# A change to a kernel

A Trainium2 kernel in raw Bass. Each change is traced through the code before it is run; then its result is given, and at the end why.

## The inputs

From the reference program:

~~~python
kernel_name = 'mk_seq_preln_d1_jaxref_r8_37d413'
~~~

The reference program's inputs, by name, type and shape:

~~~text
L0_attn_x: float32 [16, 256, 128]
L0_attn_W_in: float32 [128, 256]
L0_attn_b_in: float32 [256]
L0_attn_W_gate: float32 [128, 256]
L0_attn_b_gate: float32 [256]
L0_attn_conv_w: float32 [256, 1, 4]
L0_attn_conv_b: float32 [256]
L0_attn_A_log: float32 [256, 16]
L0_attn_D_skip: float32 [256]
L0_attn_W_delta: float32 [256, 256]
L0_attn_b_delta: float32 [256]
L0_attn_W_B: float32 [256, 16]
L0_attn_W_C: float32 [256, 16]
L0_attn_W_out: float32 [256, 128]
L0_attn_b_out: float32 [128]
L0_ffn_Wqkv: float32 [6, 128, 3072]
L0_ffn_q_scale: float32 [6, 64]
L0_ffn_k_scale: float32 [6, 64]
L0_ffn_Wo: float32 [6, 1024, 128]
L0_ffn_ln_g: float32 [6, 128]
L0_ffn_ln_b: float32 [6, 128]
L0_ffn_W1: float32 [6, 128, 682]
L0_ffn_b1: float32 [6, 682]
L0_ffn_W2: float32 [6, 341, 128]
L0_ffn_b2: float32 [6, 128]
~~~

## The kernel

This version passes the check below. Parts that the changes do not touch are left out, as marked.

~~~python
import concourse.bass as bass
from concourse import mybir
from contextlib import ExitStack
BATCH, SEQ, DIM = 16, 256, 128
TOKENS = BATCH * SEQ
P = 128
GROUP = 512
GROUPS = TOKENS // GROUP
SEQ_PER_GROUP = GROUP // SEQ
CHUNKS = SEQ // P
D_INNER, D_STATE, CONV = 256, 16, 4
MT = D_INNER // P
DEPTH, HEADS, HEAD, WINDOW = 6, 16, 64, 32
INNER = HEADS * HEAD
HALF = HEAD // 2
PAIRS = HEADS // 2
HID = int(DIM * 4 * 2 / 3)
HT = [(m * P, min(P, HID - m * P)) for m in range((HID + P - 1) // P)]
NHT = len(HT)
NLN = 4
SPAN = 2 * WINDOW
STEPS = 2
STEP_PAIRS = PAIRS // STEPS
STEP_HEADS = 2 * STEP_PAIRS
UNITS = 4
STEP_COLS = INNER // STEPS
V_BUF = 4
TS_BUF = 4
LAYER = BATCH * UNITS
# ... lines 30 to 32 left out
LAG_STAGE, LAG_MEAN, LAG_VAR, LAG_NORMED = 17, 19, 21, 22
# ... lines 34 to 36 left out
def layer_slots(e, body):
    for k in range(TURN):
        body(0, k)
    with e.Fori(0, DEPTH - 1) as l:
        for k in range(TURN, TURN + LAYER):
            body(l, k)
    for k in range(TURN, max(FINAL) + 1):
        body(DEPTH - 1, k)
# ... lines 45 to 71 left out
def build(nc, t, out):
# ... lines 73 to 75 left out
    with ctx:
# ... lines 77 to 83 left out
        def item(e, s, n):
            e.wait_ge(s[0], n + (1 + s[1]))
        def slot(e, s, n):
            e.wait_ge(s[0], n + 1)
# ... lines 88 to 90 left out
        ds = bass.ds
        x1T = sb("x1T", [P, TOKENS])
        xT = sb("xT", [P, TOKENS])
# ... lines 94 to 96 left out
        meanw = sb("meanw", [P, P])
        mask = sb("mask", [P, 2 * SPAN], bf16)
        base_q = sb("base_q", [P, CHUNKS, 2, HEAD])
        base_k = sb("base_k", [P, CHUNKS, 2, HEAD])
        tab_q = sb("tab_q", [P, CHUNKS, 2, HEAD])
        tab_k = sb("tab_k", [P, CHUNKS, 2, HEAD])
        scale_q = sb("scale_q", [P, DEPTH, HEAD])
        scale_k = sb("scale_k", [P, DEPTH, HEAD])
# ... lines 105 to 112 left out
        xs = [sb(f"xs{u}", [P, SEQ]) for u in range(2)]
# ... lines 114 to 125 left out
        def cut(cols):
            a = arena[:, at[0]:at[0] + cols]
            at[0] += cols
            assert at[0] <= ARENA, at[0]
            return a
        kT = [cut(PAIRS * (WINDOW + SEQ)).rearrange("p (a t) -> p a t", a=PAIRS) for _ in range(2)]
        vs = [cut(CHUNKS * STEP_COLS).rearrange("p (c n) -> p c n", c=CHUNKS) for _ in range(V_BUF)]
        prob = [cut(2 * STEP_HEADS * SPAN).rearrange("p (h t) -> p h t", t=SPAN) for _ in range(2)]
        ts = [cut(INNER).rearrange("p (h e) -> p h e", h=HEADS) for _ in range(TS_BUF)]
        ffn_at = at[0]
        xc, sq2, rstd = ([cut(GROUP)] for _ in range(3))
        attention_at = at[0]
        qT = [cut(PAIRS * SEQ).rearrange("p (a t) -> p a t", a=PAIRS) for _ in range(2)]
        vn = [cut(CHUNKS * STEP_COLS).rearrange("p (c n) -> p c n", c=CHUNKS) for _ in range(V_BUF)]
        probT = cut(STEP_HEADS * P).rearrange("p (h a t) -> p h a t", h=2, a=STEP_PAIRS)
        oT = cut(STEP_PAIRS * SEQ).rearrange("p (a t) -> p a t", a=STEP_PAIRS)
        sq = [cut(INNER) for _ in range(2)]
        tu = cut(2 * INNER).rearrange("p (s h e) -> p s h e", s=2, h=HEADS)
# ... lines 144 to 146 left out
        for buffers in (xc, sq2, rstd):
            buffers += [cut(GROUP) for _ in range(NLN - 1)]
        xtok = [tu.rearrange("p s h e -> p (s h e)")[:, GROUP * u:GROUP * u + GROUP].rearrange("p (c f) -> p c f", f=DIM) for u in range(2)]
        fin = [sq[0][:, GROUP * u:GROUP * u + GROUP] for u in range(2)]
        at[0] = 0
# ... lines 152 to 163 stand in the diff
        sel = cut(2 * D_STATE * P // 2).bitcast(bf16).rearrange("p (n m) -> p n m", n=2 * D_STATE)
        assert at[0] <= ffn_at
        at[0] = ffn_at
        cacc, zabs, zexp, zpos, delta, dx, gated = ([cut(GROUP) for _ in range(MT)] for _ in range(7))
        zlog = zexp
        dbx = [cut(GROUP) for _ in range(NH_BUF)]
        hst = [cut(GROUP) for _ in range(NHC)]
        c_sb = [x.rearrange("p s t -> p (s t)")[:, 0:GROUP] for x in xz]
        PAD = SEQ + CONV - 1
        xz_of = [xz, [arena[:, ffn_at + 14 * GROUP + m * SEQ_PER_GROUP * PAD:ffn_at + 14 * GROUP + (m + 1) * SEQ_PER_GROUP * PAD]
                      .rearrange("p (s t) -> p s t", s=SEQ_PER_GROUP) for m in range(MT)]]
        cacc_of = [cacc, hst[0:MT]]
        hc = cacc + [cut(GROUP) for _ in range(NHC - MT)]
        r1 = cut(GROUP)
        r2 = cut(GROUP)
        bc_parts = cut(GROUP // 2).bitcast(bf16)
# ... lines 180 to 185 stand in the diff
        TRB = ctx.enter_context(nc.psum_tensor("trb", [P, 512], f32))
        SC = ctx.enter_context(nc.psum_tensor("sc", [P, 2 * 512], f32))
        OB = ctx.enter_context(nc.psum_tensor("ob", [P, 2 * 512], f32))
        bank = [QK[:, 0:512], QK[:, 512:1024], VOB[:, :], TRB[:, :], SC[:, 0:512], SC[:, 512:1024], OB[:, 0:512], OB[:, 512:1024]]
        dA = [bank[2][:, :], bank[3][:, :]]
        const_in = sem("const_in")
        lpar_in = sem("lpar_in")
# ... lines 193 to 235 left out
        y_step = sem("y_step", NHC)
# ... lines 237 to 239 left out
        mo_used = sem("mo_used", 1)
# ... lines 241 to 243 left out
        p_var = sem("p_var")
        p_log = sem("p_log", 1)
        p_rstd = sem("p_rstd")
        p_out = sem("p_out", 1)
# ... lines 248 to 251 left out
        tabs_done = sem("tabs_done")
        lpar_done = sem("lpar_done")
        xs_ready = sem("xs_ready")
# ... lines 255 to 265 left out
        vproj_done = sem("vproj_done", 2 * UNITS)
# ... lines 267 to 286 left out
        y_done = sem("y_done", 1)
        x_next = sem("x_next", GROUPS)
        f_sum = sem("f_sum")
        f_turned = sem("f_turned", 2)
        f_ready = sem("f_ready", 2)
# ... lines 292 to 297 stand in the diff
        SKIP = {5: 0, 7: 1}
        BC = {10: 0, 11: 1}
        Z_ABS, Z_POS, Z_EXP, Z_LOG = range(4)
        PIECES = {5: ((Z_ABS, 0),), 9: ((Z_POS, 0), (Z_EXP, 0)), 11: ((Z_LOG, 0), (Z_ABS, 1)), 13: ((Z_POS, 1), (Z_EXP, 1))}
        SQUARE_AT, ROOT_AT = 5, 7
        PAIR = 2 * MT - 1
        PRODUCTS = D_STATE // 2 * PAIR + 1
        KEPT = D_STATE // 2 - 1
        def products(n):
            return n // 2 * PAIR + (PAIR if n % 2 else MT) + (1 if n == D_STATE - 1 else 0)
# ... lines 308 to 312 left out
        def group_loop(e, first, last, body):
            with e.Fori(first, last) as i:
# ... lines 315 to 319 left out
        def _(sp):
# ... lines 321 to 349 left out
            with nc.allow_non_contiguous_dma("small parameters, once"):
                for dst, src in vectors:
                    sp.dma_start(dst, src.rearrange("l p -> p l")).then_inc(lpar_in[0], 16)
                for dst, src in ((scale_q, t["L0_ffn_q_scale"]), (scale_k, t["L0_ffn_k_scale"])):
                    sp.dma_start(dst[:], src.unsqueeze(0).to_broadcast([P, DEPTH, HEAD])).then_inc(lpar_in[0], 16)
            def load_qkv(l, n):
                cols = slice(n * INNER, n * INNER + INNER)
                sp.dma_start(wqkv[:, cols], t["L0_ffn_Wqkv"][ds(l, 1), :, cols].rearrange("o p n -> p (o n)")).then_inc(wqkv_in[n][0], 16)
            def load_wo(l):
                sp.dma_start(wo[:], t["L0_ffn_Wo"][ds(l, 1), :, :].rearrange("o (a p) n -> p (o a) n", p=P)).then_inc(wo_in[0], 16)
            def load_w1(l):
                sp.dma_start(w1[:], t["L0_ffn_W1"][ds(l, 1), :, :].rearrange("o p n -> p (o n)")).then_inc(w1_in[0], 16)
            def load_w2(l):
# ... lines 363 to 365 left out
                sp.dma_start(w2[0:hn, NHT - 1:NHT, :], t["L0_ffn_W2"][ds(l, 1), h0:HID, :].rearrange("o p n -> p o n")).then_inc(w2_in[0], 16)
# ... lines 367 to 409 left out
        N_LPAR = 16 * (3 + 2 * NHT + 2)
        @block.gpsimd
        def _(pool):
# ... lines 413 to 417 left out
            for u in range(2):
                nc.gpsimd.memset(hid_last[u][:], 0.0)
                nc.gpsimd.memset(xs[u][:, 0:1], 0.0)
            nc.gpsimd.memset(xs2[:, :, 0:1], 0.0)
            for m in range(MT):
                nc.gpsimd.memset(xz_of[1][m][:, :, 0:CONV - 1], 0.0)
                last = nc.gpsimd.memset(xz[m][:, :, 0:CONV - 1], 0.0)
            last.then_inc(cleared[0], 1)
            def scan_group(g):
                for n in range(D_STATE):
                    if n % 2 and n < D_STATE - 1:
# ... lines 429 to 431 left out
                        item(pool, scan_done, g * (D_STATE * MT) + (k - NH_BUF)) if k >= NH_BUF else None
                        nc.gpsimd.tensor_tensor(dbx[k % NH_BUF], dx[MT - 1], b_sb, ALU.mult).then_inc(dbx_pool[0], 1)
                    item(pool, c_kept, g * D_STATE + n)
                    for m in range(MT):
                        k = n * MT + m
                        item(pool, scan_done, g * (D_STATE * MT) + k)
                        slot(pool, y_step, g * (D_STATE * MT) + k)
# ... lines 439 to 445 stand in the diff
                last = nc.gpsimd.memset(vs[n][0:WINDOW, 0, :], 0.0)
            last.then_inc(cleared[0], 1)
            def add_halves(U, B, u, c, j):
                slot(pool, tr_done, U * 2 + 1)
                for h in range(2):
# ... lines 451 to 453 left out
            def scale(U, B, u, c, j):
                item(pool, summed, U * 2 + 1)
                pool.wait_ge(r_done[0], U + 1)
                for h in range(2):
                    part = ts[c * 2 + j][:, 8 * h:8 * h + 8, :]
                    nc.gpsimd.tensor_tensor(part, part, rnorm[j][:, 8 * h:8 * h + 8].unsqueeze(2).to_broadcast([P, 8, HEAD]), ALU.mult) \
                        .then_inc(scaled[0], 1)
            def normalise(s, B, u, j, n):
                pool.wait_ge(rinv_ready[0], s + 1)
                for h in range(2):
                    part = prob[n % 2][:, STEP_HEADS * h:STEP_HEADS * h + STEP_HEADS, :]
                    nc.gpsimd.tensor_tensor(part, part, rinv[n % 2][:, STEP_HEADS * h:STEP_HEADS * h + STEP_HEADS].unsqueeze(2)
                                            .to_broadcast([P, STEP_HEADS, SPAN]), ALU.mult).then_inc(normed[0], 1)
# ... lines 467 to 476 left out
        def _(act_e):
            A = nc.scalar.activation
# ... lines 479 to 481 left out
            def norms_of(g0):
                for u in range(NLN):
                    item(act_e, ln_xc, g0 + u)
                    A(sq2[u], xc[u], ACT.Square).then_inc(ln_sq[0], 1)
                for u in range(NLN):
                    item(act_e, ln_var, g0 + u)
                    slot(act_e, ln_out, g0 + u)
                    A(rstd[u], bank[NLN + u][:], ACT.Ln, bias=eps[:, 0:1]).then_inc(ln_log[0], 1)
                    item(act_e, ln_log, g0 + u)
                    A(rstd[u], rstd[u], ACT.Exp, scale=-0.5).then_inc(ln_rstd[0], 1)
            group_loop(act_e, 0, GROUPS // NLN, lambda i: norms_of(i * NLN))
            def open_conv(g, u, first=False):
                for m in range(MT):
                    item(act_e, in_done, g * (2 * MT) + m)
                    slot(act_e, conv_done, g * MT + m)
                    A(xz_of[u][m][:, :, CONV - 1:], bank[m].rearrange("p (s t) -> p s t", t=SEQ), ACT.Identity,
                      bias=mpar[:, m, B_IN:B_IN + 1]).then_inc(in_used[m][0], 1)
                for m in range(MT):
# ... lines 500 to 502 left out
                    A(cacc_of[u][m].rearrange("p (s t) -> p s t", t=SEQ), xz_of[u][m][:, :, CONV - 1:], ACT.Identity,
                      scale=conv_w[:, m, CONV - 1:CONV], bias=mpar[:, m, CONV_B:CONV_B + 1]).then_inc(conv_open[0], 1)
# ... lines 505 to 508 left out
            def close_conv(g, u):
                for m in range(MT):
                    item(act_e, conv_done, g * MT + m)
                    A(act[m][:, ds(g * GROUP, GROUP)], cacc_of[u][m], ACT.Silu).then_inc(act_done[0], 1)
            act_e.wait_ge(const_in[0], N_CONST)
            A(a_neg, a_neg, ACT.Exp).then_inc(a_done[0], 1)
# ... lines 515 to 524 left out
            def prepare(g, piece, m):
                if piece == Z_ABS:
                    item(act_e, d_done, g * MT + m)
                    A(zabs[m], bank[6 + m][:], ACT.Abs, bias=mpar[:, m, B_DELTA:B_DELTA + 1]).then_inc(z_abs[0], 1)
                elif piece == Z_POS:
                    A(zpos[m], bank[6 + m][:], ACT.Relu, bias=mpar[:, m, B_DELTA:B_DELTA + 1]).then_inc(z_pos[0], 1)
                elif piece == Z_EXP:
                    item(act_e, z_abs, g * MT + m)
                    A(zexp[m], zabs[m], ACT.Exp, scale=-1.0).then_inc(z_exp[0], 1)
                else:
                    item(act_e, z_exp, g * MT + m)
                    A(zlog[m], zexp[m], ACT.Ln, bias=1.0).then_inc(z_log[0], 1)
            def split(g):
                item(act_e, bc_done, g)
                A(bc_parts, bank[6][:], ACT.Copy).then_inc(bc_step[0], 1)
                item(act_e, bc_step, g * 4 + 1)
# ... lines 541 to 552 stand in the diff
            def scan_group(g, first, last):
                def decay(n, m):
                    k = n * MT + m
                    if n == 0:
                        item(act_e, delta_done, g * MT + m)
                    act_e.wait_ge(scan_done[0], g * (D_STATE * MT) + (k + 1))
                    d3 = delta[m].rearrange("p (s t) -> p s t", t=SEQ)
                    a3 = dA[k % NDA].rearrange("p (s t) -> p s t", t=SEQ)
                    A(a3[:, :, 1:], d3[:, :, 1:], ACT.Exp, scale=a_neg[:, m, n:n + 1]).then_inc(dA_done[0], 1)
                def keep_b(n):
                    item(act_e, dbx_done, g * PRODUCTS + (products(n) - 1))
                    slot(act_e, dbx_pool, g * KEPT + n // 2)
                    A(b_sb, bank[0][:], ACT.Copy).then_inc(b_kept[0], 1)
                def keep_c(n):
                    item(act_e, c_ready, g * D_STATE + n)
                    slot(act_e, hc0_done, g * D_STATE + n)
                    slot(act_e, hc1_done, g * D_STATE + n)
                    A(c_sb[n % 2], bank[1][:], ACT.Copy).then_inc(c_kept[0], 1)
# ... lines 571 to 574 left out
                for n in range(1, D_STATE, 2):
                    decay(n, 1)
                    if n < D_STATE - 1:
                        keep_b(n)
                    keep_c(n)
                    if n + 1 < D_STATE:
                        decay(n + 1, 0)
# ... lines 582 to 587 stand in the diff
                            root_of(g + -1)
                        decay(n + 1, 1)
                        keep_c(n + 1)
                        decay(n + 2, 0)
                if not last:
                    prepare(g + 1, Z_LOG, 1)
                    split(g + 1)
            item(act_e, a_done, 1)
            for piece in (Z_ABS, Z_POS, Z_EXP, Z_LOG):
                for m in range(MT):
                    prepare(0, piece, m)
# ... lines 599 to 606 stand in the diff
                    cols = slice(512 * h, 512 * h + 512)
                    act_e.wait_ge(proj_done[0], U * 2 + h + 1)
                    A(sq[j][:, cols], QK[:, cols], ACT.Square).then_inc(sq_ready[0], 1)
            def norms(U, B, u, c, j):
                act_e.wait_ge(ssqc_ready[0], U + 1)
                A(lnv[j][:], ssqc[j][:], ACT.Ln, scale=LN_SCALE).then_inc(ln_done[0], 1)
                act_e.wait_ge(ln_done[0], U + 1)
                slot(act_e, scaled, U * 2 + 1)
                A(rnorm[j][:], lnv[j][:], ACT.Exp, scale=-0.5).then_inc(r_done[0], 1)
            def turned(U, B, u, c, j, h):
                if h == 0:
                    slot(act_e, s_done, B * STEPS + 1)
                item(act_e, tr_done, U * 2 + h)
                at_col = c * P + (WINDOW if j else 0)
                A((qT, kT)[j][u][:, 4 * h:4 * h + 4, at_col:at_col + P], TRB.rearrange("p (a t) -> p a t", a=4), ACT.Copy) \
                    .then_inc(tr_evac[0], 1)
            def v_evac(V, n, c):
                item(act_e, vproj_done, V)
                if c == 0:
                    slot(act_e, pv_done, n[0])
                A(vn[n[1] % V_BUF][:, c, :], VOB[:, :], ACT.Copy).then_inc(v_ready[0], 1)
            def exps(s, B, u, j, n):
                item(act_e, sub_done, s)
                A(prob[n % 2], prob[n % 2], ACT.Exp).then_inc(exp_done[0], 1)
            def probs_evac(s, B, u, j, n):
                for h in range(2):
                    item(act_e, pt_done, s * 2 + h)
                    A(probT[:, h], OB[:, 512 * h:512 * h + 512].rearrange("p (a t) -> p a t", a=STEP_PAIRS), ACT.Copy).then_inc(pt_evac[0], 1)
            def out_evac(s, B, u, j, n):
                item(act_e, pv_done, s)
                slot(act_e, wo_done, s)
# ... lines 638 to 649 stand in the diff
                A(xs2[0:64], x3[0:64], ACT.Copy)
                A(xs2[64:P, :, 1:SEQ], x3[64:P, :, 0:SEQ - 1], ACT.Copy).then_inc(ln_in[0], 1)
            def gelu(group, n, m, done, col):
                h0, hn = HT[m]
                act_e.wait_ge(up_done[0], n * (2 * NHT) + done + 1)
                if m == 0:
                    slot(act_e, y_done, n)
                A(gl(group, m)[0:hn], SC[0:hn, col:col + 512], ACT.Gelu, bias=lpar[0:hn, 3 + NHT + m:4 + NHT + m]).then_inc(gelu_done[0], 1)
            def layer_slot(l, k):
# ... lines 659 to 662 left out
                drain = isinstance(l, int) and l == DEPTH - 1 and k >= LAYER - PER_GROUP + LAG_UP[0]
# ... lines 664 to 674 left out
                if at_:
                    item(act_e, ln_xc, at_[1] + GROUPS)
                    A(sq2[0], xc[0], ACT.Square).then_inc(ln_sq[0], 1)
                at_ = group_at(l, k, LAG_VAR)
                if at_:
                    item(act_e, ln_var, at_[1] + GROUPS)
                    item(act_e, ln_out, at_[1] + (GROUPS - 1))
                    A(rstd[0], bank[2][:], ACT.Ln, bias=eps[:, 0:1]).then_inc(ln_log[0], 1)
                    item(act_e, ln_log, at_[1] + GROUPS)
                    A(rstd[0], rstd[0], ACT.Exp, scale=-0.5).then_inc(ln_rstd[0], 1)
# ... lines 685 to 700 left out
                if k % UNITS == 2:
                    at_ = unit_at(l, k, -2)
                    if at_:
                        stage_x(at_[1], at_[2], (k + 2) // UNITS % BATCH, l + (k + 2) // LAYER)
# ... lines 705 to 712 left out
            def with_final(l, k):
                layer_slot(l, k)
                g = final_at(l, k)
                if g is not None:
                    item(act_e, f_turned, g)
                    if g < 2:
                        item(act_e, summed, LAST_UNIT * 2 + 1)
# ... lines 720 to 729 stand in the diff
            give_credits(dve, [p_out, ln_xc, ln_out, dbx_done, scan_done, mo_used,
                               ssq_done, roped, sub_done, x_next, conv_done])
            for g in range(GROUPS):
                item(dve, x_turned, g)
                V.tensor_copy(x1T[:, g * GROUP:(g + 1) * GROUP], bank[g][:]).then_inc(x_kept[0], 1)
            def plain_norm(g0, dst):
                def body(i):
                    for u in range(NLN):
                        item(dve, ln_mean, i * NLN + (g0 + u))
                        slot(dve, ln_out, i * NLN + (g0 + u))
                        V.tensor_tensor(xc[u], x1T[:, ds((i * NLN + u) * GROUP, GROUP)], bank[u][:], ALU.subtract).then_inc(ln_xc[0], 1)
                    for u in range(NLN):
                        item(dve, ln_rstd, i * NLN + (g0 + u))
                        V.tensor_tensor(dst[:, ds((i * NLN + u) * GROUP, GROUP)], xc[u], rstd[u], ALU.mult).then_inc(ln_out[0], 1)
# ... lines 744 to 748 left out
            V.tensor_scalar(a_neg, a_neg, -1.0, None, ALU.mult).then_inc(a_done[0], 1)
            dve.wait_ge(ident_in[0], 16)
            for m in range(MT):
                V.tensor_scalar(skip[m], ident[:], mpar[:, m, D_SK:D_SK + 1], None, ALU.mult).then_inc(skip_made[0], 1)
# ... lines 753 to 766 left out
            steps = D_STATE * MT
            def inputs(g):
                cols = ds(g * GROUP, GROUP)
                item(dve, bc_step, g * 4)
                V.tensor_tensor(r1, bank[6][:], bc_parts, ALU.subtract).then_inc(bc_step[0], 1)
                for m in range(MT):
                    item(dve, z_log, g * MT + m)
                    item(dve, z_pos, g * MT + m)
                    V.tensor_tensor(delta[m], zpos[m], zlog[m], ALU.add).then_inc(delta_done[0], 1)
                item(dve, bc_step, g * 4 + 2)
                V.tensor_tensor(r2[0:32], r1[0:32], bc_parts[0:32], ALU.subtract).then_inc(bc_step[0], 1)
                for m in range(MT):
                    item(dve, delta_done, g * MT + m)
                    V.tensor_tensor(dx[m], delta[m], act[m][:, cols], ALU.mult).then_inc(dx_done[0], 1)
            def gate(g):
                cols = ds(g * GROUP, GROUP)
                slot(dve, mo_done, g)
# ... lines 784 to 789 stand in the diff
                V.scalar_tensor_tensor(out=x1T[:, cols], in0=bank[7][:], scalar=mpar[:, 0, B_OUT:B_OUT + 1], in1=x1T[:, cols],
                                       op0=ALU.add, op1=ALU.add).then_inc(mo_used[0], 1)
            def products_of(g, n, halves):
                item(dve, b_ready, g * D_STATE + n)
                for m in halves:
# ... lines 795 to 799 left out
                    V.tensor_tensor(dbx[k % NH_BUF], dx[m], bank[0][:], ALU.mult).then_inc(dbx_done[0], 1)
            def scan_of(g, n, m):
                k = n * MT + m
                item(dve, dA_done, g * steps + k)
                if n % 2 and m and n < D_STATE - 1:
                    item(dve, dbx_pool, g * KEPT + n // 2)
                else:
                    item(dve, dbx_done, g * PRODUCTS + (products(n) - (1 if n % 2 and n < D_STATE - 1 else MT - m)))
                slot(dve, (hc0_done, hc1_done)[m], g * D_STATE + n)
                V.tensor_tensor_scan(hst[k % NHC], dA[k % NDA], dbx[k % NH_BUF], 0.0, ALU.mult, ALU.add).then_inc(scan_done[0], 1)
# ... lines 810 to 819 stand in the diff
                    if n == ADD_AT and not first:
                        add_output(g + -1)
                    if n == CENTRE_AT and not first:
                        centre_output(g + -1)
                    if n % 2 == 0 and n:
# ... lines 825 to 828 left out
                    elif n % 2:
                        products_of(g, n, range(MT - 1 if n < D_STATE - 1 else MT))
                        scan_of(g, n, 0)
                    else:
                        products_of(g, n, range(MT))
                        for m in range(MT):
                            scan_of(g, n, m)
                scan_of(g, D_STATE - 1, MT - 1)
                if not last:
# ... lines 838 to 855 stand in the diff
                for h in range(2):
                    heads = slice(8 * h, 8 * h + 8)
                    src = QK[:, 512 * h:512 * h + 512].rearrange("p (h e) -> p h e", h=8)
                    dve.wait_ge(sq_ready[0], U * 2 + h + 1)
                    V.tensor_tensor(tu[:, 0, heads], src, tab[:, c, 0:1, :].to_broadcast([P, 8, HEAD]), ALU.mult)
                    V.tensor_tensor(swapped(tu[:, 1, heads]), src.rearrange("p h (s e) -> p h s e", s=2),
                                    tab[:, c, 1:2, :].rearrange("p o (s e) -> p o s e", s=2).to_broadcast([P, 8, 2, HALF]),
                                    ALU.mult).then_inc(roped[0], 1)
            def square_sums(U, B, u, c, j):
                V.tensor_reduce(ssq[j][:], sq[j].rearrange("p (h e) -> p h e", h=HEADS), op=ALU.add, axis=AX.X).then_inc(ssq_done[0], 1)
                item(dve, ssq_done, U)
                V.tensor_scalar(ssqc[j][:], ssq[j][:], NORM_FLOOR, None, ALU.max).then_inc(ssqc_ready[0], 1)
            def maxima(s, B, u, j, n):
                item(dve, s_done, s)
                scores = SC[:, :].rearrange("p (h t) -> p h t", t=SPAN)
                V.reduce_max(mx[n % 2][:], scores, AX.X).then_inc(mx_done[0], 1)
                slot(dve, pt_done, s * 2 + 1)
                dve.wait_ge(mx_done[0], s + 1)
                V.tensor_tensor(prob[n % 2], scores, mx[n % 2][:, :].unsqueeze(2).to_broadcast([P, 2 * STEP_HEADS, SPAN]), ALU.subtract) \
                    .then_inc(sub_done[0], 1)
            def sums(s, B, u, j, n):
                dve.wait_ge(exp_done[0], s + 1)
                V.tensor_reduce(rsum[n % 2][:], prob[n % 2], op=ALU.add, axis=AX.X).then_inc(sum_done[0], 1)
                dve.wait_ge(sum_done[0], s + 1)
                V.reciprocal(rinv[n % 2][:], rsum[n % 2][:]).then_inc(rinv_ready[0], 1)
            def add_x(s, B, u, j, n, col):
# ... lines 882 to 885 left out
                V.tensor_tensor(xT[:, cols], VOB[:, 0:SEQ], xT[:, cols], ALU.add).then_inc(x_added[0], 1)
            def hidden(group, n, m, done, col):
# ... lines 888 to 890 left out
                V.scalar_tensor_tensor(out=gl(group, m)[0:hn], in0=SC[0:hn, col:col + 512], scalar=lpar[0:hn, 3 + m:4 + m], in1=gl(group, m)[0:hn],
                                       op0=ALU.add, op1=ALU.mult).then_inc(hid_done[0], 1)
            def add_y(group, n):
                item(dve, y_done, n)
                cols = slice(group * GROUP, group * GROUP + GROUP)
                V.scalar_tensor_tensor(out=xT[:, cols], in0=SC[:, 0:512], scalar=lpar[:, 2:3], in1=xT[:, cols], op0=ALU.add, op1=ALU.add) \
                    .then_inc(x_next[0], 1)
            def layer_slot(l, k):
# ... lines 899 to 905 left out
                if unit and k % LAYER < UNITS:
                    dve.wait_ge(tabs_done[0], (l + k // LAYER) * UNITS + k % LAYER + 1)
# ... lines 908 to 913 left out
                if at_:
                    item(dve, ln_mean, at_[1] + GROUPS)
                    V.tensor_tensor(xc[0], xs2.rearrange("p s t -> p (s t)"), bank[2][:], ALU.subtract).then_inc(ln_xc[0], 1)
# ... lines 917 to 929 left out
                if ahead and not isinstance(l, int) and LAYER - UNITS <= (k - 1) % LAYER:
                    item(dve, roped, ahead[0] * 2 + 1)
                    layer_table(l + 1, ahead[3], ahead[4])
                at_ = group_at(l, k, LAG_NORMED)
                if at_:
                    if at_[0] == 0:
                        layer = l + (k - LAG_NORMED) // LAYER
                        V.tensor_copy(lpar[:], lpar_all[:, ds(layer, 1), :].rearrange("p o n -> p (o n)")).then_inc(lpar_done[0], 1)
                        item(dve, lpar_done, layer)
                    item(dve, ln_rstd, at_[1] + GROUPS)
                    V.scalar_tensor_tensor(out=xc[0], in0=xc[0], scalar=lpar[:, 0:1], in1=rstd[0], op0=ALU.mult, op1=ALU.mult) \
                        .then_inc(ln_aff[0], 1)
                    item(dve, ln_aff, at_[1])
                    V.tensor_scalar(xnT[:, at_[0] * GROUP:at_[0] * GROUP + GROUP], xc[0], lpar[:, 1:2], None, ALU.add).then_inc(ln_out[0], 1)
            def with_final(l, k):
                layer_slot(l, k)
                g = final_at(l, k)
                if g is not None:
                    cols = slice(g * GROUP, g * GROUP + GROUP)
                    item(dve, x_next, (DEPTH - 1) * GROUPS + g)
                    item(dve, ssq_done, LAST_UNIT)
# ... lines 951 to 962 stand in the diff
            MM = nc.tensor.matmul
            def turn(out_, in_, **kw):
                k = in_.shape[0]
                return MM(out_, lhsT=in_, rhs=ident[0:k, 0:k], is_transpose=True, **kw)
            pe.wait_ge(ident_in[0], 16)
            for g in range(GROUPS):
                pe.wait_ge(x_in[g][0], 16)
                for c in range(GROUP // P):
                    last = turn(bank[g][:, c * P:(c + 1) * P], x_tokens[g][:, c, :], start=True, stop=True)
                last.then_inc(x_turned[0], 1)
            pe.wait_ge(cleared[0], 1)
            def norms_of(i, g0):
                for u in range(NLN):
                    slot(pe, ln_xc, i * NLN + (g0 + u))
                    MM(bank[u][:], lhsT=meanw[:], rhs=x1T[:, ds((i * NLN + u) * GROUP, GROUP)], start=True, stop=True).then_inc(ln_mean[0], 1)
                for u in range(NLN):
                    item(pe, ln_sq, i * NLN + (g0 + u))
                    slot(pe, ln_log, i * NLN + (g0 + u))
                    MM(bank[NLN + u][:], lhsT=meanw[:], rhs=sq2[u], start=True, stop=True).then_inc(ln_var[0], 1)
            item(pe, x_kept, GROUPS - 1)
            group_loop(pe, 0, GROUPS // NLN, lambda i: norms_of(i, 0))
            def mamba_in(g):
                rhs = xnT[:, ds(g * GROUP, GROUP)]
                for n in range(2 * MT):
# ... lines 987 to 989 left out
                    MM(bank[n][:], lhsT=w[:, m * P:(m + 1) * P], rhs=rhs, start=True, stop=True).then_inc(in_done[0], 1)
# ... lines 991 to 1002 left out
            def bc_product(g, k):
                if k == 0:
                    item(pe, z_pos, g * MT)
                mm = MM(bank[6][:], lhsT=w_bc[:, k, :], rhs=act[k][:, ds(g * GROUP, GROUP)], start=k == 0, stop=k == MT - 1)
                if k == MT - 1:
                    mm.then_inc(bc_done[0], 1)
            def output_product(g, m, after, log=None):
                if m == 0:
                    item(pe, z_pos, after * MT + 1)
                    if log is not None:
                        slot(pe, p_log, log)
                item(pe, g_done, g * MT + m)
                mm = MM(bank[7][:], lhsT=w_out[:, m, :], rhs=gated[m], start=m == 0, stop=m == MT - 1)
                if m == MT - 1:
                    mm.then_inc(mo_done[0], 1)
            def mean_of(j):
                item(pe, mo_used, j)
                MM(bank[7][:], lhsT=meanw[:], rhs=x1T[:, ds(j * GROUP, GROUP)], start=True, stop=True).then_inc(p_mean[0], 1)
            def var_of(j):
                item(pe, p_sq, j)
                MM(bank[7][:], lhsT=meanw[:], rhs=psq, start=True, stop=True).then_inc(p_var[0], 1)
            def scan_group(g, first, last):
                def spread_b(n):
                    pe.wait_ge(dbx_done[0], g * PRODUCTS + (products(n - 1) if n else 0) + MT)
                    if n:
                        pe.wait_ge(b_kept[0], g * KEPT + n // 2 + 1)
                    MM(bank[0][:], lhsT=sel[:, n, :], rhs=bc_parts, start=True, stop=True).then_inc(b_ready[0], 1)
                def spread_c(n):
                    slot(pe, c_kept, g * D_STATE + n)
                    MM(bank[1][:], lhsT=sel[:, D_STATE + n, :], rhs=bc_parts, start=True, stop=True).then_inc(c_ready[0], 1)
# ... lines 1033 to 1035 left out
                for n in range(D_STATE + 1):
                    if n + 1 < D_STATE:
                        spread_b(n + 1)
                    for m in range(MT):
                        k = (n - 1) * MT + m
                        if k >= 0:
                            item(pe, (hc0_done, hc1_done)[m], g * D_STATE + (n - 1))
                            if n == 1:
                                item(pe, g_done, (g + -1) * MT + m) if not first else None
                            MM(bank[4 + m][:], lhsT=ident[:], rhs=hc[k % NHC], start=n == 1, stop=n == D_STATE).then_inc(y_step[0], 1)
# ... lines 1046 to 1049 left out
                    if n in DELTA and not last:
                        delta_product(g + 1, *DELTA[n], None if first else g + -1)
                    if n == MEAN_AT and not first:
                        mean_of(g + -1)
                    if n == VAR_AT and not first:
                        var_of(g + -1)
                    if n in SKIP:
                        m = SKIP[n]
                        MM(bank[4 + m][:], lhsT=skip[m], rhs=act[m][:, ds(g * GROUP, GROUP)], start=False, stop=False)
                    if n in BC and not last:
# ... lines 1060 to 1062 left out
            for n in range(2 * MT):
                item(pe, in_used[n], GROUPS - 1)
            for m in range(MT):
                for k in range(MT):
                    delta_product(0, m, k)
# ... lines 1068 to 1078 stand in the diff
                for a in range(4):
                    last = turn(TRB[:, a * P:(a + 1) * P], ts[c * 2 + j][:, 8 * h + 2 * a:8 * h + 2 * a + 2, :].rearrange("p h e -> p (h e)"),
                                start=True, stop=True)
                last.then_inc(tr_done[0], 1)
            def unit(U, B, u, c, j):
                if c == 0 and j == 0:
                    pe.wait_ge(xs_ready[0], B + 1)
                for h in range(2):
                    slot(pe, roped, U * 2 + h)
                    col = j * INNER + h * 512
                    MM(QK[:, 512 * h:512 * h + 512], lhsT=xs[u][:, c * P:(c + 1) * P], rhs=wqkv[:, col:col + 512], start=True, stop=True) \
                        .then_inc(proj_done[0], 1)
            def v_unit(V, u, c, j):
                slot(pe, v_ready, V)
                col = 2 * INNER + j * STEP_COLS
                MM(VOB[:, :], lhsT=xs[u][:, c * P:(c + 1) * P], rhs=wqkv[:, col:col + STEP_COLS], start=True, stop=True).then_inc(vproj_done[0], 1)
# ... lines 1095 to 1098 left out
            def scores(s, B, u, j, n, up0, up1, up2, down):
# ... lines 1100 to 1116 left out
                for a in range(STEP_PAIRS):
                    for b, g, t0 in windows():
                        for h in range(2):
                            d, col = slice(64 * h, 64 * h + 64), 512 * h + a * 2 * SPAN + b * SPAN
                            last = MM(SC[32 * g:32 * g + 32, col:col + SPAN], lhsT=qT[u][d, STEP_PAIRS * j + a, t0:t0 + WINDOW],
                                      rhs=kT[u][d, STEP_PAIRS * j + a, t0:t0 + SPAN], start=False, stop=True, skip_group_check=True)
                last.then_inc(s_done[0], 1)
            def probs_turn(s, B, u, j, n):
                slot(pe, o_evac, s * 2 + 1)
                for h in range(2):
                    pe.wait_ge(normed[0], s * 2 + h + 1)
                    for a in range(STEP_PAIRS):
                        src = prob[n % 2][:, (h * STEP_PAIRS + a) * 2:(h * STEP_PAIRS + a) * 2 + 2, :].rearrange("p b t -> p (b t)")
                        last = turn(OB[:, 512 * h + a * P:512 * h + a * P + P], src, start=True, stop=True)
                    last.then_inc(pt_done[0], 1)
            def values(s, B, u, j, n):
# ... lines 1133 to 1135 left out
                for a in range(STEP_PAIRS):
                    for g in range(4):
                        v = (vn if g % 2 else vs)[n % V_BUF]
                        for b in range(2):
                            for h in range(2):
                                d, keys, col = slice(64 * h, 64 * h + 64), slice(64 * b, 64 * b + 64), 512 * b + a * P + g * WINDOW
                                last = MM(OB[d, col:col + WINDOW], lhsT=v[keys, g // 2, (2 * a + h) * HEAD:(2 * a + h + 1) * HEAD],
                                          rhs=probT[keys, h, a, g * WINDOW:(g + 1) * WINDOW], start=True, stop=True, skip_group_check=True)
                last.then_inc(pv_done[0], 1)
            def project(s, B, u, j, n):
                pe.wait_ge(o_evac[0], s * 2 + 2 + o_evac[1])
                for a in range(STEP_PAIRS):
                    last = MM(VOB[:, 0:SEQ], lhsT=wo[:, STEP_PAIRS * j + a, :], rhs=oT[:, a, :], start=a == 0, stop=a == STEP_PAIRS - 1)
                last.then_inc(wo_done[0], 1)
            def up(group, n, parts, scored):
# ... lines 1151 to 1161 left out
                for b, part in enumerate(parts):
                    h0, hn = HT[part % NHT]
                    col = h0 + (HID if part >= NHT else 0)
                    MM(SC[0:hn, 512 * b:512 * b + 512], lhsT=w1[:, col:col + hn], rhs=rhs, start=True, stop=True).then_inc(up_done[0], 1)
            def down_product(group, n, scored):
# ... lines 1167 to 1169 left out
                for m in range(NHT):
                    last = MM(SC[:, 0:512], lhsT=w2[:, m, :], rhs=gl(group, m), start=m == 0, stop=m == NHT - 1)
                last.then_inc(y_done[0], 1)
            def layer_slot(l, k):
# ... lines 1174 to 1181 left out
                if var:
# ... lines 1183 to 1185 left out
                    MM(VOB[:, :], lhsT=meanw[:], rhs=sq2[0], start=True, stop=True).then_inc(ln_var[0], 1)
# ... lines 1187 to 1193 left out
                if mean:
# ... lines 1195 to 1197 left out
                    MM(VOB[:, :], lhsT=meanw[:], rhs=xs2.rearrange("p s t -> p (s t)"), start=True, stop=True).then_inc(ln_mean[0], 1)
# ... lines 1199 to 1245 left out
            def with_final(l, k):
                layer_slot(l, k)
                g = final_at(l, k)
                if g is not None:
                    item(pe, f_sum, g)
                    item(pe, roped, LAST_UNIT * 2 + 1)
                    slot(pe, f_ready, g)
# ... lines 1253 to 1259 stand in the diff
          'L0_ffn_Wo', 'L0_ffn_ln_g', 'L0_ffn_ln_b', 'L0_ffn_W1', 'L0_ffn_b1', 'L0_ffn_W2', 'L0_ffn_b2']
def constants():
    import numpy as np
    bf = mybir.dt.np(mybir.dt.bfloat16)
    f = np.float32
# ... lines 1265 to 1269 left out
    sel = np.zeros((P, 2 * D_STATE, P))
    for n in range(2 * D_STATE):
        sel[[n, 32 + n, 64 + n], n, :] = 1.0
    out["sel"] = sel.astype(bf)
    half = np.arange(0, HEAD, 2, dtype=f)
    inv_freq = (f(1.0) / np.power(f(10000.0), half / f(HEAD))).astype(f)
    pos = np.arange(SEQ, dtype=f)
    freqs = (pos[:, None] * inv_freq[None, :]).astype(f)
    freqs = np.concatenate([freqs, freqs], -1).astype(np.float64)
    base = ((half + f(0.4 * HEAD)) / f(1.4 * HEAD)).astype(f)
# ... lines 1280 to 1283 left out
    for name, sc in (("rope_q", scale * 8.0), ("rope_k", 1.0 / scale)):
        tab = np.stack([np.cos(freqs) * sc, np.sin(freqs) * sc * sign], 1) * 2.0 ** 16
# ... lines 1286 to 1302 left out
~~~

## The check

Each version is built for the chip and then run in the instruction-level simulator with its race detector on. The run must end, and the outputs must be finite and agree with the reference within bounds. A version can fail by a data race, a semaphore race, a deadlock, NaN or inf, wrong values, a read of memory that it has not written, or a refusal by the build. The simulator fills memory that was never written with NaN and refuses most reads of bytes that still belong to an earlier tile. The race detector takes semaphore waits and drains, with what follows from them, as order. Queue order serves between TensorE's matmuls and transposes, except in the row-tile case below; on another engine it does not order a compute instruction's write after an earlier compute instruction's read, whatever the distance. It also counts as data races, when nothing orders them, two engines on one PSUM bank and 32-partition quadrant, reads included; two matmuls from different row tiles of one tiling mode into one bank and quadrant; and two Pool instructions in which different Q7 cores both read or both write the same 16 partitions, the cores being counted from each operand's start partition. A wait on an engine's compute instruction covers its earlier compute instructions. Most reads of SBUF or PSUM bytes last written under another tensor's name are refused, padding included.

## Change 1, to the kernel above

~~~diff
--- before.py
+++ after.py
@@ -152,12 +152,12 @@
         act = [cut(TOKENS) for _ in range(MT)]
         x_tokens = [act[0][:, g * GROUP:(g + 1) * GROUP].rearrange("p (c f) -> p c f", f=DIM) for g in range(GROUPS)]
         NDA, NH_BUF, NHC = 2, 4, 4
+        w_out = cut(MT * DIM).rearrange("p (k n) -> p k n", k=MT)
         xz = [cut(SEQ_PER_GROUP * (SEQ + CONV - 1)).rearrange("p (s t) -> p s t", s=SEQ_PER_GROUP) for _ in range(MT)]
         w_in = cut(D_INNER)
         w_gate = cut(D_INNER)
         w_delta = cut(MT * D_INNER).rearrange("p (k n) -> p k n", k=MT)
         w_bc = cut(MT * P).rearrange("p (k n) -> p k n", k=MT)
-        w_out = cut(MT * DIM).rearrange("p (k n) -> p k n", k=MT)
         conv_w = cut(MT * CONV).rearrange("p (m k) -> p m k", m=MT)
         mpar = cut(8 * MT).rearrange("p (m k) -> p m k", m=MT)
         a_neg = cut(MT * D_STATE).rearrange("p (m n) -> p m n", m=MT)
@@ -180,6 +180,8 @@
         b_sb = cut(GROUP)
         skip = [cut(P) for _ in range(MT)]
         pxc, psq, prstd = (cut(GROUP) for _ in range(3))
+        def norm_space(j):
+            return (xc[0], sq2[0], rstd[0]) if isinstance(j, int) and j == GROUPS - 1 else (pxc, psq, prstd)
         sgate = [xT, xnT]
         QK = ctx.enter_context(nc.psum_tensor("qk", [P, INNER], f32))
         VOB = ctx.enter_context(nc.psum_tensor("vob", [P, 512], f32))
@@ -292,6 +294,8 @@
         f_out = [sem(f"f_out{u}") for u in range(2)]
         block = ctx.enter_context(nc.Block())
         ADD_AT, CENTRE_AT = 3, 5
+        FIRST_X_AT = 9
+        AT_OUTPUT, AT_MEAN, AT_CENTRE, AT_VAR, AT_ROOT, AT_SCALED, AT_X = 0, 1, 2, 3, 4, 5, 8
         OUTPUT = {0: 0, 1: 1}
         DELTA = {2: (0, 0), 4: (0, 1), 8: (1, 0), 9: (1, 1)}
         MEAN_AT, VAR_AT = 3, 6
@@ -439,7 +443,7 @@
                         nc.gpsimd.tensor_tensor(hc[k % NHC], hst[k % NHC], c_sb[n % 2], ALU.mult) \
                             .then_inc((hc0_done, hc1_done)[m][0], 1)
             group_loop(pool, 0, GROUPS, scan_group)
-            item(pool, mo_used, GROUPS - 1)
+            item(pool, y_step, GROUPS * D_STATE * MT - (2 * NHC))
             for u in range(2):
                 nc.gpsimd.memset(kT[u][:, :, 0:WINDOW], 0.0)
             for n in range(V_BUF):
@@ -541,12 +545,20 @@
                 A(bc_parts[0:64], r1[0:64], ACT.Copy).then_inc(bc_step[0], 1)
                 item(act_e, bc_step, g * 4 + 3)
                 A(bc_parts[0:32], r2[0:32], ACT.Copy).then_inc(bc_split[0], 1)
+            def stage_x(B, u, place, layer):
+                slot(act_e, x_next, layer * GROUPS + place // SEQ_PER_GROUP)
+                act_e.wait_ge(vproj_done[0], B * UNITS + UNITS)
+                col = place * SEQ
+                A(xs[u][0:64, :], xT[0:64, col:col + SEQ], ACT.Copy)
+                A(xs[u][64:P, 1:SEQ], xT[64:P, col:col + SEQ - 1], ACT.Copy).then_inc(xs_ready[0], 1)
             def square_of(j):
                 item(act_e, p_xc, j)
+                pxc, psq, prstd = norm_space(j)
                 A(psq, pxc, ACT.Square).then_inc(p_sq[0], 1)
             def root_of(j):
                 item(act_e, p_var, j)
                 slot(act_e, p_out, j)
+                pxc, psq, prstd = norm_space(j)
                 A(prstd, bank[7][:], ACT.Ln, bias=eps[:, 0:1]).then_inc(p_log[0], 1)
                 item(act_e, p_log, j)
                 A(prstd, prstd, ACT.Exp, scale=-0.5).then_inc(p_rstd[0], 1)
@@ -582,6 +594,9 @@
                         if not last:
                             for piece, m in PIECES.get(n, ()):
                                 prepare(g + 1, piece, m)
+                        if n == FIRST_X_AT and last:
+                            item(act_e, p_out, 0)
+                            stage_x(0, 0, 0, 0)
                         if n == SQUARE_AT and not first:
                             square_of(g + -1)
                         if n == ROOT_AT and not first:
@@ -599,8 +614,6 @@
             split(0)
             item(act_e, dA_clear, NDA - 1)
             scan_loop(act_e, scan_group)
-            square_of(GROUPS - 1)
-            root_of(GROUPS - 1)
             def squares(U, B, u, c, j):
                 slot(act_e, ssq_done, U)
                 for h in range(2):
@@ -638,12 +651,6 @@
                 for b in range(2):
                     dst = oT.rearrange("p a (c b t) -> p a c b t", c=CHUNKS, b=2)[:, :, :, b]
                     A(dst, OB[:, 512 * b:512 * b + 512].rearrange("p (a c t) -> p a c t", a=STEP_PAIRS, c=CHUNKS), ACT.Copy).then_inc(o_evac[0], 1)
-            def stage_x(B, u, place, layer):
-                slot(act_e, x_next, layer * GROUPS + place // SEQ_PER_GROUP)
-                act_e.wait_ge(vproj_done[0], B * UNITS + UNITS)
-                col = place * SEQ
-                A(xs[u][0:64, :], xT[0:64, col:col + SEQ], ACT.Copy)
-                A(xs[u][64:P, 1:SEQ], xT[64:P, col:col + SEQ - 1], ACT.Copy).then_inc(xs_ready[0], 1)
             def stage_norm(group, n):
                 act_e.wait_ge(x_added[0], n * (SEQ_PER_GROUP * STEPS) + SEQ_PER_GROUP * STEPS)
                 x3 = xT[:, group * GROUP:group * GROUP + GROUP].rearrange("p (s t) -> p s t", t=SEQ)
@@ -720,10 +727,17 @@
                     else:
                         act_e.wait_ge(f_out[g % 2][0], g // 2 * 16)
                     A(xtok[g % 2], bank[g % 2].rearrange("p (c f) -> p c f", f=DIM), ACT.Copy).then_inc(f_ready[0], 1)
+            def with_last_norm(l, k):
+                with_final(l, k)
+                if isinstance(l, int) and l == 0:
+                    if k == AT_CENTRE:
+                        square_of(GROUPS - 1)
+                    if k == AT_ROOT:
+                        root_of(GROUPS - 1)
+                    if k == AT_X:
+                        item(act_e, p_out, GROUPS - 1)
             act_e.wait_ge(cleared[0], 2)
-            item(act_e, p_out, GROUPS - 1)
-            stage_x(0, 0, 0, 0)
-            layer_slots(act_e, with_final)
+            layer_slots(act_e, with_last_norm)
         @block.vector
         def _(dve):
             V = nc.vector
@@ -784,6 +798,9 @@
                 for m in range(MT):
                     item(dve, y_step, g * steps + (steps - MT + m))
                     V.tensor_tensor(gated[m], bank[4 + m][:], sgate[m][:, cols], ALU.mult).then_inc(g_done[0], 1)
+            def layer_table(layer, c, j):
+                tab, base, sc = (tab_q, tab_k)[j], (base_q, base_k)[j], (scale_q, scale_k)[j]
+                V.tensor_tensor(tab[:, c], base[:, c], sc[:, ds(layer, 1), :].to_broadcast([P, 2, HEAD]), ALU.mult).then_inc(tabs_done[0], 1)
             def add_output(g):
                 cols = ds(g * GROUP, GROUP)
                 item(dve, mo_done, g)
@@ -810,10 +827,12 @@
             def centre_output(j):
                 item(dve, p_mean, j)
                 item(dve, mo_used, j)
+                pxc, psq, prstd = norm_space(j)
                 V.tensor_tensor(pxc, x1T[:, ds(j * GROUP, GROUP)], bank[7][:], ALU.subtract).then_inc(p_xc[0], 1)
             def scale_output(j):
                 item(dve, g_done, j * MT + (MT - 1))
                 item(dve, p_rstd, j)
+                pxc, psq, prstd = norm_space(j)
                 V.tensor_tensor(xT[:, ds(j * GROUP, GROUP)], pxc, prstd, ALU.mult).then_inc(p_out[0], 1)
             def scan_group(g, first, last):
                 for n in range(D_STATE):
@@ -838,18 +857,16 @@
                     inputs(g + 1)
                 if not first:
                     scale_output(g + -1)
+                if last:
+                    for c in range(CHUNKS):
+                        for j in range(2):
+                            layer_table(0, c, j)
                 gate(g)
             for n in range(NDA):
                 item(dve, in_used[2 + n], GROUPS - 1)
                 V.memset(dA[n].rearrange("p (s t) -> p s t", t=SEQ)[:, :, 0:1], 0.0).then_inc(dA_clear[0], 1)
             inputs(0)
             scan_loop(dve, scan_group)
-            add_output(GROUPS - 1)
-            centre_output(GROUPS - 1)
-            scale_output(GROUPS - 1)
-            def layer_table(layer, c, j):
-                tab, base, sc = (tab_q, tab_k)[j], (base_q, base_k)[j], (scale_q, scale_k)[j]
-                V.tensor_tensor(tab[:, c], base[:, c], sc[:, ds(layer, 1), :].to_broadcast([P, 2, HEAD]), ALU.mult).then_inc(tabs_done[0], 1)
             def rope(U, B, u, c, j):
                 tab = (tab_q, tab_k)[j]
                 slot(dve, summed, U * 2 + 1)
@@ -951,12 +968,19 @@
                     slot(dve, f_turned, g)
                     V.tensor_tensor(fin[g % 2], x1T[:, cols], xT[:, cols], ALU.add).then_inc(f_sum[0], 1)
             dve.wait_ge(lpar_in[0], N_LPAR)
+            def with_last_norm(l, k):
+                with_final(l, k)
+                if isinstance(l, int) and l == 0:
+                    if k == AT_OUTPUT:
+                        add_output(GROUPS - 1)
+                    if k == AT_CENTRE:
+                        centre_output(GROUPS - 1)
+                    if k == AT_SCALED:
+                        scale_output(GROUPS - 1)
+                    if k == AT_X:
+                        item(dve, p_out, GROUPS - 1)
             dve.wait_ge(cleared[0], 2)
-            for c in range(CHUNKS):
-                for j in range(2):
-                    layer_table(0, c, j)
-            item(dve, p_out, GROUPS - 1)
-            layer_slots(dve, with_final)
+            layer_slots(dve, with_last_norm)
         @block.tensor
         def _(pe):
             give_credits(pe, [y_step, mo_done, vproj_done, tr_done, s_done, pt_done, pv_done, wo_done, y_done, f_turned])
@@ -1068,11 +1092,6 @@
             for k in range(MT):
                 bc_product(0, k)
             scan_loop(pe, scan_group)
-            for m in range(MT):
-                output_product(GROUPS - 1, m, GROUPS - 1, GROUPS - 1)
-            mean_of(GROUPS - 1)
-            var_of(GROUPS - 1)
-            item(pe, p_out, GROUPS - 1)
             def transposes(U, B, u, c, j, h):
                 slot(pe, tr_evac, U * 2 + h)
                 item(pe, scaled, U * 2 + h)
@@ -1253,7 +1272,19 @@
                     for c in range(GROUP // P):
                         last = turn(bank[g % 2][:, c * P:(c + 1) * P], fin[g % 2][:, c * P:(c + 1) * P], start=True, stop=True)
                     last.then_inc(f_turned[0], 1)
-            layer_slots(pe, with_final)
+            def with_last_norm(l, k):
+                with_final(l, k)
+                if isinstance(l, int) and l == 0:
+                    if k == AT_OUTPUT:
+                        for m in range(MT):
+                            output_product(GROUPS - 1, m, GROUPS - 1, GROUPS - 1)
+                    if k == AT_MEAN:
+                        mean_of(GROUPS - 1)
+                    if k == AT_VAR:
+                        var_of(GROUPS - 1)
+                    if k == AT_SCALED:
+                        item(pe, p_log, GROUPS - 1)
+            layer_slots(pe, with_last_norm)
 _NAMES = ['L0_attn_x', 'L0_attn_W_in', 'L0_attn_b_in', 'L0_attn_W_gate', 'L0_attn_b_gate', 'L0_attn_conv_w',
           'L0_attn_conv_b', 'L0_attn_A_log', 'L0_attn_D_skip', 'L0_attn_W_delta', 'L0_attn_b_delta', 'L0_attn_W_B',
           'L0_attn_W_C', 'L0_attn_W_out', 'L0_attn_b_out', 'L0_ffn_Wqkv', 'L0_ffn_q_scale', 'L0_ffn_k_scale',
~~~

### Trace

1. Hunks in order.
 - `w_out` is cut right after `act`, so `xz`, `w_in`, `w_gate`, `w_delta` and `w_bc` move up 256 columns.
 - `norm_space(j)` gives `xc[0], sq2[0], rstd[0]` for the last group instead of `pxc, psq, prstd`.
 - Constants `FIRST_X_AT` and `AT_*` are new.
 - Pool's wait before the `kT`/`vs` memsets becomes `y_step` instead of `mo_used`.
 - ACT: `stage_x` is defined earlier and called at scan step 9 of the last group; `square_of`/`root_of` of the last group move to slots 2 and 4.
 - DVE: `layer_table(0, c, j)` moves into the last `scan_group`, before `gate(g)`; add, centre and scale move to slots 0, 2 and 5.
 - PE: `output_product`, `mean_of` and `var_of` move to slots 0, 1 and 3, with a `p_log` wait at slot 5.

2. Arena columns, attention view: `kT` is 2 x 8 x 288 = 4608; `vs` is 4 x 1024, to 8704; `prob` is 2 x 1024, to 10752; `ts` is 4 x 1024, to 14848 = `ffn_at`. So `ts[0]` is 10752..11776 and `vs[3]` with c = 1 is 8192..8704.

 Mamba view after the change: `act` to 8192, `w_out` 8192..8448, `xz` (2 x 518) to 9484, `w_in` and `w_gate` to 9996, `w_delta` to 10508, `w_bc` to 10764, `conv_w` to 10772, `mpar` 10772..10788. The total is unchanged, so space is no issue.

3. Does the new norm space collide? From `ffn_at`, `xc[0]`, `sq2[0]`, `rstd[0]` are offsets 0..1536, which are `cacc[0]`, `cacc[1]`, `zabs[0]`. `hc[0]` and `hc[1]` are `cacc`, last read by PE for k = 28, 29. The last `gate` waits `y_step` through k = 31, on DVE, before `centre_output`. `pxc..prstd` lie at offsets 14336..15872, exactly `tu`, which `rope` writes at once; the move avoids that. Inside the scan j is at most GROUPS-2, so `pxc` still serves there. This closes.

4. PE slot 0 projects into banks 0 and 1. Are the scan's readers finished? PE's final `y_step` matmuls wait `hc0_done`/`hc1_done` for n = 15. Those follow `scan_done` (so the DVE products from bank 0) and `c_kept` (so ACT's copy from bank 1). Banks 2 and 3, the `dA` tiles, are covered by the same scans. This closes.

5. Bank 7: `var_of` at slot 3, ACT's Ln read at slot 4, and PE's `item(pe, p_log, GROUPS - 1)` at slot 5. The first attention use of OB is `probs_turn`, which needs `normed`; the exact slot is in left-out lines, but it follows projection, turn, scores and exp. No conflict shows. TURN is also left out, so whether slot 8 lies in the static prefix cannot be read here.

6. Early `stage_x(0,0,0,0)`: it reads `xT` columns 0..255, and `item(act_e, p_out, 0)` orders it after group 0's `scale_output`. The last group's gate uses other columns. It is ordered.

7. Pool's new wait is `y_step` up to count 256 - 8 = 248. The memsets touch columns below 8192 only: `kT` edges and `vs[n][0:WINDOW, 0, :]`, the last at 7680..8192. That is `act`, read by PE's SKIP matmuls at n = 5, 7 and by DVE's `dx`. A `y_step` item near the end of the last group is past both. `w_out` at 8192 is not touched. This closes.

8. `layer_table(0, c, j)` now runs at the end of the last `scan_group`. It reads `sc[:, ds(layer, 1), :]`, that is `scale_q`/`scale_k`. Who writes them, and is DVE ordered after? The writer is `sp.dma_start(dst[:], src.unsqueeze(0)...).then_inc(lpar_in[0], 16)`. The printed DVE wait that covers it is `dve.wait_ge(lpar_in[0], N_LPAR)`, and the `+ 2` in `N_LPAR = 16 * (3 + 2 * NHT + 2)` is these two loads. That wait stands after `scan_loop(dve, scan_group)` and after the definition of `with_final`. Formerly the four tables followed it; now they precede it. The waits printed in the scan are on `y_step`, `g_done`, `p_rstd`, `dA_done` and the like, none descended from `lpar_in`. The Trainium skill's DMA page says that only the full completion count shows a DMA has landed, and that one queue does not order completions. The read of `scale_q` is therefore unordered with the DMA write: a data race. Left-out DVE lines 744-748 and 753-766 could hold another wait; nothing printed suggests one.

9. A second place: `add_output(GROUPS - 1)` at slot 0 reads `mpar[:, 0, B_OUT:B_OUT + 1]` at column 10772 + B_OUT, inside head 0 of `ts[0]`. Pool's `add_halves` for U = 0 fills `ts[0]` (c*2 + j = 0) from `tu`. Its printed wait is `slot(pool, tr_done, U * 2 + 1)`, a credit; its other lines are left out, but its source is signalled by `roped`. On DVE, `with_final(0, 0)` comes first; the `tabs_done` wait at k = 0 places unit 0's rope in that call. So `roped` is incremented before `add_output`, which then sits on `mo_done`. Pool may overwrite `mpar` meanwhile. `w_out` was moved out of `prob[1]`/`ts[0]`, but `mpar` stayed. This is a write by Pool against a DVE read with no printed order: again a race, with a wrong bias if Pool wins.

10. `gated` at offsets 6144..7168 lies in `vn[0]`/`vn[1]`; its reader, `output_product`, is in PE slot 0 and `v_evac` needs a `vproj_done`. The slot of `v_unit` is left out, so this is not counted.

11. Cycle check: PE unit 0 needs `xs_ready` (ACT step 9), DVE `rope` needs `sq_ready`, then PE product, DVE add, PE mean, DVE centre, ACT square, PE var, ACT root, DVE scale. Each slot index does not fall along that chain, so no deadlock shows.

12. Weighing: the `scale_q`/`scale_k` read ahead of the `lpar_in` wait is met first, on every schedule; the `mpar` overwrite follows in slot 0. Both are unordered accesses to SBUF, so the race detector is expected to stop this version, ahead of any value error.

Verdict before the run: it fails with a data race (chance of passing: 6 in 100).

### Result

The version failed with a data race.

~~~text
RaceCondition: Single-core race (core 0)
READ(scale_q) without proper synchronization with prior op WRITE(scale_q) that updates lpar_in to 160, but this READ only waited on lpar_in >= 0. The prior op is SDMA packets on HWDGE queue of SP (qSPDynamicHW) engines 0,1,2,3,4,5,6,7,8,9,10,11,12,13,14,15 (#43 on engine 0).
Prior Instruction I-96 :  SP DMACopy out=[dt.float32@scale_q_set:[[384, 128], [1, 384]]] in=[dt.float32@in_L0_ffn_q_scale_set:[[0, 128], [1, 384]]] queue=qSPDynamicHW mode=Copy oob_is_err=True cce_op=AluOpType.bypass single_packet=False ant_dge_precooked=True  update:S[lpar_in]+=16
Current Instruction I-9834 : DVE TensorTensor out=[dt.float32@tab_q_set:[[256, 128], [1, 128]]] in=[dt.float32@base_q_set:[[256, 128], [1, 128]], dt.float32@scale_q_set:[[384, 128], [0, 2], [1, 64]]] op=AluOpType.mult  update:S[tabs_done]++1
~~~

## Trying a fix

Step 8 found it: DVE's `layer_table(0, c, j)` reads `scale_q` before `dve.wait_ge(lpar_in[0], N_LPAR)`. The prior DMA raises `lpar_in` to 160; the read waited for 0. `N_LPAR` is 176, so the complete wait must precede the tables. Step 9's `mpar` overlap needs mending too.

~~~diff
--- before.py
+++ after.py
@@ -154,4 +154,5 @@
         NDA, NH_BUF, NHC = 2, 4, 4
         w_out = cut(MT * DIM).rearrange("p (k n) -> p k n", k=MT)
+        mpar = cut(8 * MT).rearrange("p (m k) -> p m k", m=MT)
         xz = [cut(SEQ_PER_GROUP * (SEQ + CONV - 1)).rearrange("p (s t) -> p s t", s=SEQ_PER_GROUP) for _ in range(MT)]
         w_in = cut(D_INNER)
@@ -160,5 +161,4 @@
         w_bc = cut(MT * P).rearrange("p (k n) -> p k n", k=MT)
         conv_w = cut(MT * CONV).rearrange("p (m k) -> p m k", m=MT)
-        mpar = cut(8 * MT).rearrange("p (m k) -> p m k", m=MT)
         a_neg = cut(MT * D_STATE).rearrange("p (m n) -> p m n", m=MT)
         sel = cut(2 * D_STATE * P // 2).bitcast(bf16).rearrange("p (n m) -> p n m", n=2 * D_STATE)
@@ -859,4 +859,5 @@
                     scale_output(g + -1)
                 if last:
+                    dve.wait_ge(lpar_in[0], N_LPAR)
                     for c in range(CHUNKS):
                         for j in range(2):
@@ -968,5 +969,4 @@
                     slot(dve, f_turned, g)
                     V.tensor_tensor(fin[g % 2], x1T[:, cols], xT[:, cols], ALU.add).then_inc(f_sum[0], 1)
-            dve.wait_ge(lpar_in[0], N_LPAR)
             def with_last_norm(l, k):
                 with_final(l, k)
~~~

The moved wait covers both scale tables and still precedes later `lpar` work. `mpar` now takes columns 8448 to 8464, outside `ts[0]` and Pool's early memsets; the arena total is unchanged. That place lies in `vs[3]`, chunk 1, whose first fill likely follows the last norm. The remaining risks are that left-out write, the base tables' own DMA wait, and the left-out slots around `gated` and OB. A pass is more likely than not. Chance of passing: 77 in 100.

The patched version failed with a data race.

~~~text
RaceCondition: Single-core race (core 0)
READ(arena) without proper synchronization with prior op WRITE(arena) which is DVE instruction #644, but this READ is only synchronized with DVE instructions through #642.
Prior Instruction I-9887 : DVE TensorTensor out=[dt.float32@arena_set+29728:[[30976, 128], [64, 8], [-32, 2], [1, 32]]] in=[dt.float32@qk_set:[[1024, 128], [1, 512]], dt.float32@tab_k_set+192:[[256, 128], [0, 8], [1, 64]]] op=AluOpType.mult  update:S[roped]++1
Current Instruction I-13965 :  PE Matmult wait:S[p_sq]>=8 out=[dt.float32@ob_set+512:[[1024, 128], [1, 512]]] in=[dt.float32@arena_set+29696:[[30976, 128], [1, 512]], dt.float32@meanw_set:[[128, 128], [1, 128]]] start_tensor_calc=True stop_tensor_calc=True tile_size=(128, 128) tile_position=(0, 0)  update:S[p_var]++1
~~~

### A second try, on top of the first

The `scale_q` race is gone and a fault it hid now shows; the first patch fell short of finding it. `var_of` still multiplies `psq`, though `square_of(GROUPS - 1)` fills `sq2[0]`. The PE read begins at arena column 29696: `ffn_at` 14848 plus offset 14848, which is `psq` and also the start of `tu[:, 1]`. The prior write, DVE #644, is `rope`'s sine half for `tab_k`: column 192 is chunk 1, so unit 3. The read is ordered only through DVE #642. Even when ordered, it would take rope data for squares. Step 3 counted the norm space as moved for all users. A repair must give the matmul the buffer that ACT filled. An added wait would keep the wrong operand. `centre_output`, `scale_output`, `square_of` and `root_of` already use `norm_space`; `var_of` is the one printed user left.

~~~diff
--- before.py
+++ after.py
@@ -1045,5 +1045,5 @@
             def var_of(j):
                 item(pe, p_sq, j)
-                MM(bank[7][:], lhsT=meanw[:], rhs=psq, start=True, stop=True).then_inc(p_var[0], 1)
+                MM(bank[7][:], lhsT=meanw[:], rhs=norm_space(j)[1], start=True, stop=True).then_inc(p_var[0], 1)
             def scan_group(g, first, last):
                 def spread_b(n):
~~~

For the last group `norm_space(j)[1]` is `sq2[0]`, outside `tu`, and `item(pe, p_sq, j)` already orders ACT's write before the read. Inside the scan `j` is an expression or at most GROUPS-2, so `psq` stays in use there. No count, wait or space changes. What remains is a later fault beyond slot 3, in bank 7 against a left-out OB user or in the slot 8 waits; neither shows in printed lines. Chance of passing: 86 in 100.

The patched version passed the check.

The run confirms the two patches together; the patched version was not run on a chip. They cure both reported faults: the scale tables wait for their loads, and `var_of` reads the squares that ACT wrote. The `mpar` hunk was never tested alone, so it is not proven, and its "likely follows the last norm" guesses at left-out lines. The early tables now wait inside the last scan group; nothing of the change is given up.

## Why change 1 failed

The deciding rule comes from the Trainium skill's DMA page: only the full completion count shows that a DMA's data has landed. Before the change, DVE's complete wait on `lpar_in` stood ahead of the four `layer_table` calls. A chip lacks that order too once the calls precede it, so a stale read is possible. The long scan makes it improbable in practice; not run.

The second fault has another rule: a result moved to another buffer must be read there by every engine that uses it. Before the change, the last group's ACT square and PE's `var_of` shared `psq`, the wait on `p_sq` ordered the pair, and the later `item(pe, p_out, GROUPS - 1)` kept that norm ahead of attention's use of the same columns.

The trace in hindsight. Step 8 decided it, and the message confirms its pair.
- Step 3 is false in "exactly `tu`": `tu` is offsets 13824..15872, and `pxc..prstd` fill only 14336..15872.
- Step 3's "This closes" is false as well: PE's `var_of` was not moved to the new norm space. The second run shows this.
- Step 7's "count 256 - 8 = 248" is off by one: `item` adds 1, so the wait is for 249 beyond the credits.

Step 9's `mpar` overwrite rests on left-out lines of `add_halves` and of the slots. It is likely, but no run reported it; the patched version removes the overlap with `ts[0]`. Steps 5 and 10 leaned on left-out slots. The result settles step 8's doubt about unseen waits.

To carry over. When work is moved earlier on an engine, list the DMA waits that cover what it reads and check that each still precedes it. When buffers are renamed through a helper, check every reader and writer, on every engine.
